# A change to a kernel

A Trainium2 kernel in raw Bass. Each change is traced through the code before it is run; then its result is given, and at the end why.

## The inputs

From the reference program:

~~~python
kernel_name = 'mk_adaln_d1_jaxref_r8_e971c3'
~~~

The reference program's inputs, by name, type and shape:

~~~text
L0_attn_x: float32 [1, 2048, 256]
L0_attn_w_qa: float32 [256, 96]
L0_attn_q_a_norm_w: float32 [96]
L0_attn_w_qb: float32 [96, 3072]
L0_attn_w_kva: float32 [256, 128]
L0_attn_kv_a_norm_w: float32 [64]
L0_attn_w_kvb: float32 [64, 4096]
L0_attn_w_o: float32 [2048, 256]
L0_ffn_w_gate: float32 [256, 8]
L0_ffn_wi_0: float32 [8, 256, 128]
L0_ffn_wi_1: float32 [8, 256, 128]
L0_ffn_wo: float32 [8, 128, 256]
L0_c: float32 [1, 256]
L0_wmod: float32 [256, 1536]
~~~

## The kernel

This version passes the check below. Parts that the changes do not touch are left out, as marked.

~~~python
import itertools
import math
from contextlib import ExitStack
import numpy as np
import concourse.bass as bass
import concourse.mybir as mybir
F32 = mybir.dt.float32
F32R = mybir.dt.float32r
BF16 = mybir.dt.bfloat16
F16 = mybir.dt.float16
U32 = mybir.dt.uint32
ACT = mybir.ActivationFunctionType
ALU = mybir.AluOpType
AXX = mybir.AxisListType.X
P = 128
S, D = 2048, 256
H, QL, KVL = 16, 96, 64
DN, DR, DV = 128, 64, 128
E, M = 8, 128
NT = S // P
NP = H // 2
KD = D // P
BT = 4
NB = NT // BT
BW = BT * P
SCALE = 1.0 / math.sqrt(DN + DR)
LN_EPS, RMS_EPS = 1e-5, 1e-6
# ... lines 28 to 34 stand in the diff
FIRST_UNIT = []
for _k, (_, _g, _) in enumerate(ITEMS):
    FIRST_UNIT.append(len(UNITS))
    UNITS += [(_k, 2 * _n, None) for _n in range(2 * _g)] + [(_k, BT * _g, 0), (_k, BT * _g + 2, 2)]
NU = len(UNITS)
FIRST_UNIT.append(NU)
CHUNKS = [(_k, _t, _c, BT if _c < _g else _t + 1) for _k, (_, _g, _) in enumerate(ITEMS) for _t in range(BT) for _c in range(_g + 1)]
NC = len(CHUNKS)
FIRST_CHUNK = [2 * u for u in FIRST_UNIT]
PT_RING, SHIFTS, Q_SLOTS, MAXIMA = 4, 4, 3, 4
AHEAD, PREP_AHEAD = 5, 6
# ... lines 46 to 52 stand in the diff
    PREP_ROUND[_p] = min([CHUNK_ROUND[FIRST_CHUNK[2 * _p]] - PREP_AHEAD] + [r - 4 for r in PREP_ROUND[_p + 1:_p + 2]])
ROUNDS = range(PREP_ROUND[0], NU + 2)
# ... lines 55 to 60 stand in the diff
assert len(SHIFT_AT) == len(ITEM_MAX_AT) == NI and len(PREP_AT) == 4 * len(PAIRS)
WORK_ORDER = []
for _r in ROUNDS:
    WORK_ORDER += [("max", c) for c in CHUNKS_AT[_r]]
    WORK_ORDER += [("shift", SHIFT_AT[_r])] if _r in SHIFT_AT else []
    WORK_ORDER += [("q", *PREP_AT[_r])] if _r in PREP_AT and PREP_AT[_r][1] < 3 else []
WORK = {w: n for n, w in enumerate(WORK_ORDER)}
def seen_by(n):
    use = WORK_ORDER[n]
    return {"max": "v", "shift": "a", "q": "va"}[use[0]] if use[0] != "q" or use[2] < 2 else ""
SEEN = {e: [0, *itertools.accumulate(e in seen_by(n) for n in range(len(WORK_ORDER)))] for e in "av"}
def live(u, half):
    d = UNITS[u][2]
    return 0 if d is None else (d + half) * P
def seed_on_vector(u):
    return UNITS[u][2] == 2
OPS = [0, *itertools.accumulate(1 if d is None else 2 for _, _, d in UNITS)]
SEEDS = {e: [0, *itertools.accumulate(seed_on_vector(u) == (e == "v") for u in range(NU))] for e in "av"}
ENDS = [0, *itertools.accumulate(d is not None for _, _, d in UNITS)]
def adaln_block_kernel(nc, x, w_qa, q_norm, w_qb, w_kva, kv_norm, w_kvb, w_o, w_gate, wi_0, wi_1, wo, c, wmod,
                       cos_t, sin_t, cos_k, sin_k, out):
    stack = ExitStack()
    def sb(scope, name, shape, dt=F32):
        return scope.enter_context(nc.sbuf_tensor(name, shape, dt))
    def sem(name):
        return stack.enter_context(nc.semaphore(name))
    with stack:
        pair0, pair1 = (stack.enter_context(nc.psum_tensor(f"pair{n}", [P, 2, BW], F32)) for n in range(2))
        bank = [pair[:, half, :] for pair in (pair0, pair1) for half in range(2)]
        bank += [stack.enter_context(nc.psum_tensor(f"bank{n}", [P, BW], F32)) for n in range(4, 8)]
        lat = sb(stack, "lat", [P, NT, H * KVL])
        w_vo = sb(stack, "w_vo", [P, NP, D])
        rowsum = sb(stack, "rowsum", [P, NT, H])
        ident = sb(stack, "ident", [P, P])
        gates = sb(stack, "gates", [P, 2, D])
# ... lines 96 to 108 left out
        wq_dram = nc.dram_tensor("wq_parts", (2, NP, QL, 3 * P), F32, kind="Internal").ap()
# ... lines 110 to 113 left out
def prepare(nc, sb, sem, k):
    bank, lat, ident, modc, gates, neg_half = k["bank"], k["lat"], k["ident"], k["modc"], k["gates"], k["neg_half"]
# ... lines 116 to 118 left out
    with ExitStack() as own:
# ... lines 120 to 135 left out
        wq_hi = sb(own, "wq_hi", [QL, NP, 3 * P], F32R)
        wq_lo = sb(own, "wq_lo", [QL, NP, 3 * P], F32R)
# ... lines 138 to 187 left out
        with nc.Block() as block:
            @block.sync
            def _(sp):
                sp.dma_start(wqb, k["w_qb"].rearrange("p (h n) -> p h n", h=H)).then_inc(ld_qb, 16)
                for kd in range(KD):
                    sp.dma_start(ccol[:, kd:kd + 1], k["c"][0, kd * P:kd * P + P].rearrange("(p a) -> p a", a=1)).then_inc(ld_c, 16)
                sp.dma_start(qnw[:, :], k["q_norm"].rearrange("(p a) -> p a", a=1)).then_inc(ld_qb, 16)
                sp.dma_start(wm, k["wmod"].rearrange("(k p) n -> p k n", p=P)).then_inc(ld_mod, 16)
                sp.dma_start(wa[:, :, 0:QL], k["w_qa"].rearrange("(k p) n -> p k n", p=P)).then_inc(ld_a, 16)
                sp.dma_start(wa[:, :, QL:], k["w_kva"].rearrange("(k p) n -> p k n", p=P)).then_inc(ld_a, 16)
                sp.dma_start(wov, k["w_o"].rearrange("(h p) n -> p h n", p=P)).then_inc(ld_o, 16)
                sp.wait_ge(wqh_ok, 4 + len(moves))
                sp.wait_ge(wql_ok, 4 + len(moves))
                for part, w in enumerate((wq_hi, wq_lo)):
                    raw = w[:, :, :].bitcast(F32)
                    sp.dma_start(wq_dram[part, 0:NP].rearrange("g p n -> p g n"), raw).then_inc(wq_out, 16)
                sp.wait_ge(wq_out, 32)
            @block.gpsimd
            def _(pool):
                pool.memset(ident[:, :], 0.0).then_inc(consts, 1)
                pool.memset(ident16[:, :], 0.0).then_inc(consts, 1)
                pool.memset(mask16[:, :], 0.0).then_inc(consts, 1)
                pool.memset(neg_half[:, :], -0.5).then_inc(consts, 1)
                pool.memset(values[:, :, 2 * KVL:], 1.0).then_inc(consts, 1)
                pool.wait_ge(consts, 5)
                for m in (ident, ident16):
                    pool.affine_select(out=m[:, :], in_=m[:, :], compare_op=ALU.not_equal, fill=1.0, base=0,
                                       pattern=[[-1, P]], channel_multiplier=1).then_inc(consts, 1)
                pool.affine_select(out=mask16[:, :], in_=mask16[:, :], compare_op=ALU.is_ge, fill=MASKED, base=0,
# ... lines 217 to 223 stand in the diff
                                       op=ALU.pow).then_inc(rms_ok, 1)
                    pool.wait_ge(kk_v, b * 12 + 12)
                    pool.tensor_tensor(out=kk[:, :, KVL:KVL + DR], in0=kk[:, :, KVL:KVL + DR], in1=krot[:, :, :],
                                       op=ALU.add).then_inc(kk_ok, 1)
                    pool.wait_ge(kk_a, b * (3 * BT) + 3 * BT)
                    vb = values[:, bass.ds(b * BT, BT), :]
                    pool.tensor_copy(vb[:, :, KVL:2 * KVL], kk[:, :, 0:KVL]).then_inc(vh_ok, 1)
                    pool.wait_ge(vh_ok, b + 1)
                    pool.tensor_tensor(out=vb[:, :, 0:KVL], in0=kk[:, :, 0:KVL], in1=vb[:, :, KVL:2 * KVL],
                                       op=ALU.subtract).then_inc(vl_ok, 1)
            @block.scalar
            def _(act):
                act.dma_start(kvnw[:, :], k["kv_norm"].rearrange("(p a) -> p a", a=1)).then_inc(ld_kvb, 16)
                act.dma_start(wkvb, k["w_kvb"].rearrange("p (h n) -> p h n", h=H)).then_inc(ld_kvb, 16)
                act.dma_start(xs[:, :, :], k["x"].rearrange("a (t p) d -> p (a t) d", p=P)).then_inc(ld_x, 16)
                act.dma_start(ck[:, :, :], k["cos_k"].rearrange("(t p) n -> p t n", p=P)).then_inc(ld_rope, 16)
                act.dma_start(sk[:, :, :], k["sin_k"].rearrange("(t p) n -> p t n", p=P)).then_inc(ld_rope, 16)
                act.wait_ge(ld_c, 16 * KD)
                act.activation(csilu[:, :], ccol[:, :], ACT.Silu).then_inc(silu_c, 1)
                for n, (kind, g) in enumerate(groups):
                    if n % 2 == 0:
                        act.wait_ge(wt_mm, n + 1)
# ... lines 246 to 257 left out
                    for kd in range(KD):
                        act.wait_ge(xt_mm, b * KD + kd + 1)
                        act.activation(ht[:, kd, :], bank[kd][:, :], ACT.Identity, scale=modc[:, 1, kd:kd + 1],
                                       bias=modc[:, 0, kd:kd + 1]).then_inc(ht_ok, 1)
                def turn(b, last):
                    for t in range(BT):
                        act.wait_ge(a_mm, b * BT + t + 1)
                        of = bank[2 + t][:, :]
                        for n, (a, w) in enumerate(((0, QL), (QL, KVL))):
                            act.activation(junk[:, t, a:a + w], of[:, a:a + w], ACT.Square, scale=1.0 / math.sqrt(w),
                                           accum_out=ms[:, t, n:n + 1]).then_inc(ms_ok, 1)
                    act.wait_ge(rms_ok, b + 1)
                    for t in range(BT):
                        of = bank[2 + t][:, :]
                        act.wait_ge(kk_v, b * (3 * BT) + 3 * t + 3)
                        act.activation(qn[:, t, :], of[:, 0:QL], ACT.Copy, scale=rms[:, t, 0:1]).then_inc(kk_a, 1)
                        for at in (0, KVL + DR):
                            act.activation(kk[:, t, at:at + KVL], of[:, QL:QL + KVL], ACT.Copy,
                                           scale=rms[:, t, 1:2]).then_inc(kk_a, 1)
                    if not last:
                        normed(b + 1)
                    for n, (hi, _) in enumerate(kt):
# ... lines 280 to 286 stand in the diff
            def _(dve):
                dve.sem_inc(lo_ok, 3)
                dve.wait_ge(ld_kvb, 32)
                dve.tensor_scalar(wkvb, wkvb, kvnw[:, :], None, ALU.mult).then_inc(wscaled, 1)
                dve.wait_ge(ld_qb, 32)
                dve.tensor_scalar(wqb, wqb, qnw[:, :], SCALE, ALU.mult, ALU.mult).then_inc(wscaled, 1)
                dve.wait_ge(silu_c, 1)
                for kd in range(KD):
                    dve.tensor_copy(crep[:, kd, :], csilu[:, kd:kd + 1].to_broadcast([P, P])).then_inc(crep_ok, 1)
                for n, (kind, g) in enumerate(groups):
                    if n % 2 == 1:
                        dve.wait_ge(wt_mm, n + 1)
                        to, of = group_out(kind, g)
                        dve.tensor_copy(to, of).then_inc(wt_v, 1)
                dve.wait_ge(ld_x, 16)
                for t in range(NT):
                    dve.bn_stats(stats[:, t, :], xs[:, t, :]).then_inc(st_ok, 1)
                dve.wait_ge(st_ok, NT)
                for t in range(NT):
                    dve.bn_aggr(mv[:, t, :], stats[:, t, :]).then_inc(mv_ok, 1)
                dve.wait_ge(mv_ok, NT)
                dve.tensor_scalar(rstd[:, :], mv[:, :, 1], LN_EPS, None, ALU.add).then_inc(var_ok, 1)
# ... lines 309 to 337 left out
                for n in range(NP // 2):
# ... lines 339 to 345 left out
                                          mv[:, bass.ds(b * BT + t, 1), 0:1].rearrange("p a n -> p (a n)"),
                                          rstd[:, bass.ds(b * BT + t, 1)], ALU.subtract, ALU.mult).then_inc(xn_ok, 1)
                def turn(b, last):
                    if not last:
                        dve.wait_ge(xt_mm, b * KD + KD)
                        dve.memset(turnstile[:, :], 0.0)
                        normalise(b + 1)
                    dve.wait_ge(ms_ok, b * 2 * BT + 2 * BT)
                    dve.tensor_scalar(rms[:, :, :], ms[:, :, :], RMS_EPS, None, ALU.add).then_inc(mse_ok, 1)
                    for t in range(BT):
                        rope = bank[2 + t][:, QL + KVL:QL + KVL + DR]
                        ckt = ck[:, bass.ds(b * BT + t, 1), :].rearrange("p a n -> p (a n)")
                        skt = sk[:, bass.ds(b * BT + t, 1), :].rearrange("p a n -> p (a n)").rearrange("p (i e) -> p i e", e=2)
                        dve.tensor_tensor(out=kk[:, t, KVL:KVL + DR], in0=rope, in1=ckt, op=ALU.mult).then_inc(kk_v, 1)
                        swapped = rope.rearrange("p (i e) -> p i e", e=2)
                        to = krot[:, t, :].rearrange("p (i e) -> p i e", e=2)
                        for e in range(2):
                            dve.tensor_tensor(out=to[:, :, e], in0=swapped[:, :, 1 - e], in1=skt[:, :, e],
                                              op=ALU.mult).then_inc(kk_v, 1)
                    for n, (hi, lo) in enumerate(kt):
                        dve.wait_ge(hi_ok, b * 3 + n + 1)
                        dve.tensor_tensor(out=block_of(lo, n, b), in0=product_of(n), in1=block_of(hi, n, b).bitcast(F32),
# ... lines 368 to 374 stand in the diff
            def _(pe):
                pe.wait_ge(consts, 8)
                pe.wait_ge(wscaled, 1)
                for kind, g in groups:
                    n, step, rows, of = {"q": (g, 4, QL, wqb), "k": (4 + g, 8, KVL, wkvb), "v": (6 + g, 8, KVL, wkvb)}[kind]
                    at = DN if kind == "v" else 0
                    if kind == "q":
                        pe.wait_ge(wscaled, 2)
                    for j in range(step):
                        last = pe.transpose(bank[n][:, j * (BW // step):j * (BW // step) + rows],
                                            of[:, step * g + j, at:at + P], ident[0:rows, 0:rows])
                    last.then_inc(wt_mm, 1)
                pe.wait_ge(wt_a, 4)
                pe.wait_ge(wt_v, 4)
                for g in range(2):
                    for j in range(8):
                        last = pe.matmul(bank[g][0:QL, j * KVL:j * KVL + KVL], wqb_t[:, 8 * g + j, :], wk_t[:, 8 * g + j, :],
                                         start=True, stop=True)
                    last.then_inc(abs_mm, 1)
                pe.wait_ge(ld_mod, 16)
                pe.wait_ge(silu_c, 1)
                for j, part in enumerate((0, 1, 3, 4)):
# ... lines 397 to 409 left out
                for n in range(NP // 2):
# ... lines 411 to 416 left out
                pe.wait_ge(vo_ok, NP // 2)
# ... lines 418 to 420 left out
                    for kd in range(KD):
                        for t in range(BT):
                            last = pe.transpose(bank[kd][:, t * P:t * P + P], xn[:, t, kd * P:kd * P + P], ident[:, :])
                        last.then_inc(xt_mm, 1)
                def turn(b, last_turn):
                    pe.wait_ge(ht_ok, b * KD + KD)
                    for t in range(BT):
                        for kd in range(KD):
                            last = pe.matmul(bank[2 + t][:, 0:QL + KVL + DR], ht[:, kd, t * P:t * P + P], wa[:, kd, :],
                                             start=(kd == 0), stop=(kd == KD - 1))
                        last.then_inc(a_mm, 1)
                    if not last_turn:
                        flip(b + 1)
                    pe.wait_ge(kk_ok, b + 1)
                    pe.wait_ge(kk_a, b * (3 * BT) + 3 * BT)
                    for n, at in enumerate((0, KVL)):
                        pe.wait_ge(lo_ok, b * 3 + 3)
                        for t in range(BT):
                            last = pe.transpose(bank[6 + n][:, t * P:t * P + P], kk[:, t, at:at + P], ident[:, :])
                        last.then_inc(kk_mm, 1)
                    pe.wait_ge(lo_ok, b * 3 + (3 + 1))
                    for t in range(BT):
# ... lines 443 to 449 stand in the diff
    bank, lat, rowsum, ident, wq_dram, values = k["bank"], k["lat"], k["rowsum"], k["ident"], k["wq_dram"], k["values"]
    ident16, mask16 = k["ident16"], k["mask16"]
    kt_hi, kt_lo = (k["kt_a_hi"], k["kt_b_hi"]), (k["kt_a_lo"], k["kt_b_lo"])
    ql = (k["ql_hi"], k["ql_lo"])
    s_pair = [k["pair0"], k["pair1"]]
    o_bank, work_bank = bank[4:6], bank[6:8]
    with ExitStack() as own:
        wq = [sb(own, f"wq_pair_{p}", [QL, 3 * P], F32R) for p in ("hi", "lo")]
        turn_by = sb(own, "turn_by", [P, 2, 2, BW])
        q_hi = sb(own, "q_hi", [P, Q_SLOTS, 2, BW], F32R)
        q_lo = sb(own, "q_lo", [P, Q_SLOTS, 2, BW], F32R)
        qf = sb(own, "qf", [P, 2, BW])
        pt = sb(own, "pt", [P, PT_RING, 2, BW])
        pt_lo = sb(own, "pt_lo", [P, PT_RING, 2, BW], F16)
        shift = sb(own, "shift", [P, SHIFTS, BW])
        mx = k["gates"][:, 0, 0:MAXIMA * BT * NG].rearrange("p (m t g) -> p m t g", t=BT, g=NG)
        nmx = sb(own, "nmx", [P, 2, BT])
        spread = sb(own, "spread", [P, 2, BT, P], F32R)
        ones_r = sb(own, "ones_r", [P, P], F32R)
        wq_in = sem("wq_in")
        turn_in = [sem(f"turn_in_{n}") for n in range(2)]
        q_sum = sem("q_sum")
# ... lines 472 to 476 left out
        work_done = sem("work_done")
        work_seen = {e: sem(f"work_seen_{e}") for e in "av"}
        item_max = sem("item_max")
# ... lines 480 to 486 left out
        def wait_seen(eng, n):
            use = WORK_ORDER[n]
# ... lines 489 to 495 left out
        with nc.Block() as block:
            @block.sync
            def _(sp):
                weights_of = None
                weights_in = 0
                for p, (hp, g) in enumerate(PAIRS):
                    if hp != weights_of:
                        weights_of, weights_in = hp, weights_in + 1
                        if p > 0:
                            sp.wait_ge(work_done, WORK[("q", p - 1, 2)] + 1)
                        for part in range(2):
                            sp.dma_start(wq[part][:, :].bitcast(F32), wq_dram[part, hp]).then_inc(wq_in, 16)
                    if p > 1:
                        sp.wait_ge(q_sum, 2 * p - 2)
                    for n, name in enumerate(("cos_t", "sin_t")):
                        of = k[name].rearrange("d (j g p) -> d j g p", j=BT, g=NG)[:, :, g, :]
                        for half in range(2):
                            sp.dma_start(turn_by[half * DR:half * DR + DR, p % 2, n, :].rearrange("d (j p) -> d j p", j=BT),
                                         of).then_inc(turn_in[p % 2], 16)
                sp.wait_ge(wq_in, 32 * weights_in)
                for n in range(2):
                    sp.wait_ge(turn_in[n], 64 * (len(PAIRS) // 2))
# ... lines 518 to 600 left out
            def _(dve):
# ... lines 602 to 624 left out
                def maximum(c):
                    item, t, part, n = CHUNKS[c]
                    w = WORK[("max", c)]
                    dve.wait_ge(work_done, w + 1)
                    dve.tensor_reduce(out=mx[:, item % MAXIMA, t, part:part + 1], in_=work_of(w)[:, 0:n * P], axis=AXX,
                                      op=ALU.max).then_inc(work_seen["v"], 1)
                def item_shift(item):
                    g = ITEMS[item][1]
                    wait_seen(dve, WORK[("max", FIRST_CHUNK[item + 1] - 1)])
                    dve.tensor_reduce(out=nmx[:, item % 2, :], in_=mx[:, item % MAXIMA, :, 0:g + 1], axis=AXX, op=ALU.max,
                                      negate=True).then_inc(item_max, 1)
                    dve.wait_ge(item_max, item + 1)
                    if item > 1:
                        dve.wait_ge(work_done, WORK[("shift", item - 2)] + 1)
                    dve.tensor_tensor(out=spread[:, item % 2], in0=ident[:, :].unsqueeze(1).to_broadcast([P, BT, P]),
                                      in1=nmx[:, item % 2, :].unsqueeze(2).to_broadcast([P, BT, P]),
                                      op=ALU.mult).then_inc(spread_ok, 1)
                def seed(u):
                    item = UNITS[u][0]
                    dve.wait_ge(exp_done, OPS[u - 1])
                    wait_seen(dve, WORK[("shift", item)])
                    dve.tensor_copy(s_pair[u % 2][:, :, 2 * P:],
                                    shift[:, item % SHIFTS:item % SHIFTS + 1, 2 * P:].to_broadcast([P, 2, 2 * P])).then_inc(seeded["v"], 1)
                def evacuate(u):
                    item, _, d = UNITS[u]
                    hp, g, h = ITEMS[item]
                    of = o_bank[d // 2][:, :].rearrange("p (t m) -> p t m", t=2)
                    tiles = slice(BT * g + d, BT * g + d + 2)
                    head = 2 * hp + h
                    dve.wait_ge(pv_done, u + 1)
                    dve.tensor_reduce(out=lat[:, tiles, head * KVL:head * KVL + KVL],
                                      in_=of[:, :, 0:2 * KVL].rearrange("p t (a n) -> p t n a", a=2), axis=AXX,
                                      op=ALU.add).then_inc(o_seen, 1)
                    dve.tensor_copy(rowsum[:, tiles, head:head + 1], of[:, :, 2 * KVL:2 * KVL + 1]).then_inc(o_seen, 1)
                for r in ROUNDS:
                    for c in CHUNKS_AT[r]:
                        maximum(c)
                    if r in ITEM_MAX_AT:
                        item_shift(ITEM_MAX_AT[r])
                    p, part = PREP_AT.get(r, (0, 4))
                    if part < 3:
                        query_turn(p, part)
                    if 0 <= r + 2 < NU and seed_on_vector(r + 2):
                        seed(r + 2)
                    if r >= 2 and UNITS[r - 2][2] is not None:
                        evacuate(r - 2)
            @block.tensor
            def _(pe):
                def query_products(p, part):
                    hp, g = PAIRS[p]
                    n = WORK[("q", p, part)]
                    if part == 0:
                        loads = 1 + sum(a[0] != b[0] for a, b in zip(PAIRS[:p], PAIRS[1:p + 1]))
                        pe.wait_ge(wq_in, 32 * loads)
                    if n >= 2:
                        wait_seen(pe, n - 2)
                    w = [wq[a][:, part * P:part * P + P] for a in range(2)]
                    x = [ql[a][:, g * BW:g * BW + BW] for a in range(2)]
                    for m, (a, b) in enumerate(((0, 0), (0, 1), (1, 0))):
                        last = pe.matmul(work_of(n)[:, :], w[a], x[b], start=(m == 0), stop=(m == 2))
                    last.then_inc(work_done, 1)
                def maximum(c):
                    item, t, part, n = CHUNKS[c]
                    _, g, h = ITEMS[item]
                    w = WORK[("max", c)]
                    wait_seen(pe, w - 2)
                    if c == FIRST_CHUNK[item]:
                        pe.wait_ge(q_hi_ok, item + 1)
                    cols = max(n * P, 2 * P)
                    to, diagonal = work_of(w), part == g
                    q = q_hi[:, item // 2 % Q_SLOTS, h, t * P:t * P + P]
                    last = pe.matmul(to[:, 0:cols], q, kt_hi[h][:, part * BW:part * BW + cols], start=True, stop=not diagonal)
                    if diagonal:
                        last = pe.matmul(to[:, (n - 1) * P:n * P], ident16[:, :], mask16[:, :], start=False, stop=True)
                    last.then_inc(work_done, 1)
# ... lines 700 to 725 left out
                    item, j, d = UNITS[u]
                    at = u % PT_RING
                    if u == FIRST_UNIT[item] and item > 0:
                        pe.wait_ge(o_seen, 4 * item)
                    for half in range(2):
                        pe.wait_ge(low_ok, OPS[u + 1] - (0 if d is None or half else 1))
                        for t in range(0 if d is None else d + half, BT):
                            to, col = o_bank[t // 2], (t % 2) * 2 * P
                            mine = slice(t * P, t * P + P)
                            end = d is not None and t == d + half
                            pe.matmul(to[:, col:col + 2 * KVL + 1], cut(pt[:, at, half, mine]), values[:, j + half, 0:2 * KVL + 1],
                                      start=(u == FIRST_UNIT[item] and half == 0 and t % 2 == 0), stop=False, skip_group_check=True)
                            last = pe.matmul(to[:, col + KVL:col + 2 * KVL + 1], pt_lo[:, at, half, mine],
                                             values[:, j + half, KVL:2 * KVL + 1], start=False, stop=end, skip_group_check=True)
                    last.then_inc(pv_done, 1)
                pe.wait_ge(consts_ok, 1)
                for pair in s_pair:
                    for half in range(2):
                        last = pe.matmul(pair[:, half, :], ones_r[:, :], kt_hi[0][:, 0:BW], start=True, stop=True)
                last.then_inc(opened, 1)
                for r in ROUNDS:
# ... lines 747 to 753 stand in the diff
                    p, part = PREP_AT.get(r, (0, 3))
                    if part < 3:
                        query_products(p, part)
                    if r >= 2:
                        weigh(r - 2)
def cut(a):
    return a.bitcast(BF16).rearrange("p (n e) -> p n e", e=2)[:, :, 1]
def experts(nc, sb, sem, k):
    bank, lat, rowsum, ident, gates = k["bank"], k["lat"], k["rowsum"], k["ident"], k["gates"]
    modc, neg_half, turnstile = k["modc"], k["neg_half"], k["turnstile"]
    up_bank = ((bank[0], bank[1]), (bank[6], bank[7]))
    down_bank, front_bank = bank[2:4], bank[4:6]
    with ExitStack() as own:
        xs = sb(own, "xs_again", [P, NT, D])
        w_vo = k["w_vo"]
        wvo_hi = sb(own, "wvo_hi", [P, NP, D], F32R)
        wvo_lo = sb(own, "wvo_lo", [P, NP, D], F32R)
        wi_hi = [sb(own, f"wi_{n}_hi", [P, KD, E, M], F32R) for n in range(2)]
        wi_lo = [sb(own, f"wi_{n}_lo", [P, KD, E, M], F32R) for n in range(2)]
        wo_hi = sb(own, "wo_hi", [P, E, D], F32R)
        wo_lo = sb(own, "wo_lo", [P, E, D], F32R)
# ... lines 775 to 778 left out
        lat_hi = sb(own, "lat_hi", [P, NP, P], F32R)
        lat_lo = sb(own, "lat_lo", [P, NP, P], F32R)
# ... lines 781 to 824 left out
        inner_ok = sem("inner_ok")
        inh_ok, inl_ok = sem("inh_ok"), sem("inl_ok")
        down_mm = sem("down_mm")
        down_read = sem("down_read")
        lat_slots = ((lat_hi, lat_lo), tuple(w[:, :, :].rearrange("p a (j n) -> p (a j) n", n=P) for w in (inner_hi, inner_lo)))
        def lat_slot(t, first):
            return lat_slots[t % 2 if first else 0]
        def att_bank(t, first):
            return down_bank[t % 2] if first else front_bank[0]
        PASSES = ((0, 0), (0, 1), (1, 0))
        front_tile = {e: e for e in range(BT)}
        NORM_AT = BT
        with nc.Block() as block:
            @block.sync
            def _(sp):
                sp.dma_start(xs[:, :, :], k["x"].rearrange("a (t p) d -> p (a t) d", p=P)).then_inc(dma["x2_in"], 16)
                for i, (n, kd) in enumerate(pieces):
                    if i == len(stage):
                        sp.wait_ge(w_lo, 1)
                        sp.dma_start(wo[:, :, :], k["wo"].rearrange("e p d -> p e d")).then_inc(dma["wo_in"], 16)
                    if i >= len(stage):
                        sp.wait_ge(w_lo, 2 + i - len(stage))
# ... lines 847 to 853 stand in the diff
            @block.gpsimd
            def _(pool):
                pool.iota(places[:, :], pattern=[[1, E]], base=0, channel_multiplier=0).then_inc(place_i, 1)
                pool.wait_ge(place_i, 1)
                pool.tensor_copy(placesf[:, :], places[:, :]).then_inc(place_f, 1)
                pool.memset(euler[:, :], math.e).then_inc(place_f, 1)
                def normalise_sums(f, t):
                    pool.wait_ge(flipped, f * (2 * BT) + (2 * t + 2))
                    tile = bass.ds(f * BT + t, 1)
                    pool.tensor_tensor(out=lat_n[:, t % 2], in0=lat[:, tile, :].rearrange("p a (h n) -> p (a h) n", h=H),
                                       in1=rden[:, tile, :].rearrange("p a h -> p (a h)").unsqueeze(2).to_broadcast([P, H, KVL]),
                                       op=ALU.mult).then_inc(latn_ok, 1)
                def turn(f, last):
                    for t in (2, 3):
                        normalise_sums(f, t)
                    pool.wait_ge(var2_ok, f + 1)
                    pool.tensor_tensor(out=rstd[:, :], in0=rstd[:, :], in1=neg_half[:, 0:BT], op=ALU.pow).then_inc(rstd2_ok, 1)
                    if not last:
                        for t in (0, 1):
                            normalise_sums(f + 1, t)
                    pool.wait_ge(gap_ok, f + 1)
                    pool.tensor_tensor(out=ratio[:, :], in0=euler[:, :], in1=gap[:, :], op=ALU.pow).then_inc(ratio_ok, 1)
                pool.wait_ge(place_f, 2)
                pool.wait_ge(rden_ok, 1)
# ... lines 878 to 884 stand in the diff
            def _(act):
                def flip_high(f, t, first=False):
                    if not first:
                        act.wait_ge(att_mm, f * BT + t)
                    elif t >= 2:
                        act.wait_ge(att_mm, t - 1)
                    for half in range(2):
                        act.wait_ge(flipped, f * (2 * BT) + (4 + 2 * t + half + 1))
                        act.activation(lat_slot(t, first)[0][:, 4 * half:4 * half + 4, :].rearrange("p j n -> p (j n)"),
                                       front_bank[half][:, :], ACT.Copy).then_inc(lath_ok, 1)
                def normed(f):
                    for kd in range(KD):
                        act.wait_ge(xt2_mm, f * KD + (kd + 1))
                        act.activation(ht[:, kd, :], front_bank[kd][:, :], ACT.Identity, scale=modc[:, 3, kd:kd + 1],
                                       bias=modc[:, 2, kd:kd + 1]).then_inc(ht2_ok, 1)
                def normed_high(f):
                    act.wait_ge(ht2_ok, f * KD + KD)
                    for kd in range(KD):
                        act.activation(ht_hi[:, kd, :], ht[:, kd, :], ACT.Copy).then_inc(hth_ok, 1)
                def expert_silu(b, e):
                    act.wait_ge(up_mm, b * E + (e + 1))
                    act.wait_ge(inl_ok, b * E + (e + 1))
# ... lines 907 to 915 left out
                            flip_high(f, front_tile[e])
                        if e == E - 2 and not last:
                            act.wait_ge(up_mm, b * E + E)
                            normed_high(f)
                        if e < E - 1:
                            expert_silu(b, e + 1)
                            expert_high(b, e + 1)
                        elif not last:
                            expert_silu(f, 0)
                            expert_high(f, 0)
                        if e == NORM_AT and not last:
                            normed(f)
                act.activation(wvo_hi[:, :, :], w_vo[:, :, :], ACT.Copy).then_inc(w_hi, 1)
                flip_high(0, 0, True)
                for i, (n, kd) in enumerate(pieces):
                    if i + 1 < BT:
                        flip_high(0, i + 1, True)
                    act.wait_ge(wi_in[i], 16)
                    act.activation(wi_hi[n][:, kd], stage[i % len(stage)], ACT.Copy).then_inc(w_hi, 1)
                normed(0)
                normed_high(0)
                act.wait_ge(whole_ok, 1)
# ... lines 938 to 944 stand in the diff
            def _(dve):
                def flip_low(f, t, first=False):
                    hi, lo = (w[:, :, :].rearrange("p j n -> p (j n)") for w in lat_slot(t, first))
                    for half in range(2):
                        at = slice(half * BW, half * BW + BW)
                        dve.wait_ge(lath_ok, f * (2 * BT) + (2 * t + half + 1))
                        dve.tensor_tensor(out=lo[:, at], in0=front_bank[half][:, :], in1=hi[:, at].bitcast(F32),
                                          op=ALU.subtract).then_inc(latl_ok, 1)
                def add_attention(f, t, first=False):
                    tile = xs[:, bass.ds(f * BT + t, 1), :].rearrange("p a d -> p (a d)")
                    dve.wait_ge(att_mm, f * BT + (t + 1))
                    dve.tensor_tensor(out=tile, in0=att_bank(t, first)[:, 0:D], in1=tile, op=ALU.add).then_inc(y_ok, 1)
                    dve.wait_ge(y_ok, f * BT + (t + 1))
                    dve.memset(turnstile[:, :], 0.0)
                    dve.bn_stats(stats[:, t, :], tile).then_inc(st2_ok, 1)
                def normalise(f):
                    dve.wait_ge(st2_ok, f * BT + BT)
                    dve.memset(turnstile[:, :], 0.0)
                    for t in range(BT):
                        dve.bn_aggr(mv[:, t, :], stats[:, t, :]).then_inc(mv2_ok, 1)
                    dve.wait_ge(mv2_ok, f * BT + BT)
                    dve.tensor_scalar(rstd[:, :], mv[:, :, 1], LN_EPS, None, ALU.add).then_inc(var2_ok, 1)
# ... lines 967 to 1051 left out
                    n, kd = pieces[i]
                    dve.wait_ge(w_hi, 2 + i)
                    dve.tensor_tensor(out=wi_lo[n][:, kd], in0=stage[i % len(stage)], in1=wi_hi[n][:, kd].bitcast(F32),
                                      op=ALU.subtract).then_inc(w_lo, 1)
                flip_low(0, 0, True)
                dve.wait_ge(dma["x2_in"], 16)
                for t in range(BT):
                    if t + 1 < BT:
                        flip_low(0, t + 1, True)
                    add_attention(0, t, True)
                    if t < len(pieces) - 1:
                        piece_low(t)
                piece_low(len(pieces) - 1)
                normalise(0)
                dve.wait_ge(dma["wo_in"], 16)
                dve.tensor_tensor(out=wo[:, :, :], in0=wo[:, :, :],
                                  in1=gates[:, 1:2, :].to_broadcast([P, E, D]), op=ALU.mult).then_inc(whole_ok, 1)
                normed_low(0)
                dve.wait_ge(w_hi, 2 + len(pieces))
                dve.tensor_tensor(out=wo_lo[:, :, :], in0=wo[:, :, :], in1=wo_hi[:, :, :].bitcast(F32),
                                  op=ALU.subtract).then_inc(w_lo, 1)
                dve.wait_ge(place_f, 2)
# ... lines 1074 to 1080 stand in the diff
            def _(pe):
                def flip(f, t, first=False):
                    pe.wait_ge(latn_ok, f * BT + (t + 1))
                    if t > 0 and first:
                        pe.wait_ge(lath_ok, 2 * t)
                        pe.wait_ge(latl_ok, 2 * t)
                    elif t > 0:
                        pe.wait_ge(y_ok, f * BT + t)
                    flat = lat_n[:, t % 2].rearrange("p h n -> p (h n)")
                    for half in range(2):
                        for j in range(4):
                            at = (4 * half + j) * P
                            last = pe.transpose(front_bank[half][:, j * P:j * P + P], flat[:, at:at + P], ident[:, :])
                        last.then_inc(flipped, 1)
                def project(f, t, first=False):
                    pe.wait_ge(lath_ok, f * (2 * BT) + (2 * t + 2))
                    pe.wait_ge(latl_ok, f * (2 * BT) + (2 * t + 2))
                    if first and t >= 2:
                        pe.wait_ge(y_ok, t - 1)
                    for g in range(NP):
                        for a, w in PASSES:
                            last = pe.matmul(att_bank(t, first)[:, 0:D], lat_slot(t, first)[a][:, g, :], (wvo_hi, wvo_lo)[w][:, g, :],
                                             start=(g == 0 and a == w), stop=(g == NP - 1 and a == 1))
# ... lines 1104 to 1148 left out
                            up(b, e + 1)
                        elif not last:
                            up(f, 0)
                        if e in front_tile and not last:
                            project(f, front_tile[e])
                        if e == NORM_AT + 1 and not last:
                            flip_normed(f)
                        down(b, e)
                        if e == E - 2 and not last:
                            gate(f)
                pe.sem_inc(flipped, 4)
                pe.sem_inc(down_mm, 2 * BT)
                flip(0, 0, True)
                for t in range(BT):
                    if t + 1 < BT:
                        flip(0, t + 1, True)
                    if t == 0:
                        pe.wait_ge(w_lo, 1)
                    project(0, t, True)
                flip_normed(0)
                pe.wait_ge(dma["wg_in"], 16)
                gate(0)
# ... lines 1171 to 1177 stand in the diff
         "L0_attn_w_kvb", "L0_attn_w_o", "L0_ffn_w_gate", "L0_ffn_wi_0", "L0_ffn_wi_1", "L0_ffn_wo", "L0_c", "L0_wmod"]
def rotary_tables():
    inv = (np.float32(1.0) / np.float32(10000.0) ** (np.arange(0, DR, 2, dtype=np.float32) / np.float32(DR))).astype(np.float32)
    freqs = np.outer(np.arange(S, dtype=np.float32), inv).astype(np.float32)
    emb = np.concatenate((freqs, freqs), -1)
    return np.cos(emb).astype(np.float32), np.sin(emb).astype(np.float32)
def kernel(**inputs):
    import concourse.bacc as bacc
    from concourse.bass_utils import run_bass_kernel_spmd
    nc = bacc.Bacc("TRN2", target_bir_lowering=False, num_devices=1)
    cos, sin = rotary_tables()
    signs = np.where(np.arange(DR) % 2 == 0, np.float32(-1), np.float32(1))
    grouped = [np.ascontiguousarray(t.reshape(BT, NG, P, DR).transpose(3, 1, 0, 2).reshape(DR, S)) for t in (cos, sin)]
    tables = {"rope_cos_by_feature": grouped[0], "rope_sin_by_feature": grouped[1],
              "rope_cos_by_token": cos, "rope_sin_by_token": sin * signs}
    arrays = {f"in_{n}": np.ascontiguousarray(inputs[n]) for n in NAMES} | tables
    args = [nc.dram_tensor(n, a.shape, mybir.dt.from_np(a.dtype), kind="ExternalInput").ap() for n, a in arrays.items()]
    out = nc.dram_tensor("out_0", (1, S, D), F32, kind="ExternalOutput").ap()
    adaln_block_kernel(nc, *args, out)
    result = run_bass_kernel_spmd(nc, [arrays], core_ids=[0])
    return result.results[0]["out_0"]
~~~

## The check

Each version is built for the chip and then run in the instruction-level simulator with its race detector on. The run must end, and the outputs must be finite and agree with the reference within bounds. A version can fail by a data race, a semaphore race, a deadlock, NaN or inf, wrong values, a read of memory that it has not written, or a refusal by the build. The simulator fills memory that was never written with NaN and refuses most reads of bytes that still belong to an earlier tile.

## Change 1, to the kernel above

~~~diff
--- before.py
+++ after.py
@@ -28,7 +28,7 @@
 MASKED = -1.0e30
 P_SCALE = 1024.0
 NG = NT // BT
-PAIRS = [(hp, g) for hp in range(NP) for g in (3, 1, 2, 0)]
+PAIRS = [(hp, g) for hp in range(NP) for g in ((3, 1, 2, 0) if hp else (0, 1, 2, 3))]
 ITEMS = [(hp, g, h) for hp, g in PAIRS for h in range(2)]
 NI = len(ITEMS)
 UNITS = []
@@ -46,7 +46,8 @@
 CHUNK_ROUND = [0] * NC
 for _c in reversed(range(NC)):
     _due = FIRST_UNIT[CHUNKS[_c][0]] - AHEAD
-    CHUNK_ROUND[_c] = _due if _c + 2 >= NC else min(_due, CHUNK_ROUND[_c + 1], CHUNK_ROUND[_c + 2] - 1)
+    _most = 3 if _c < FIRST_CHUNK[6] else 2
+    CHUNK_ROUND[_c] = _due if _c + _most >= NC else min(_due, CHUNK_ROUND[_c + 1], CHUNK_ROUND[_c + _most] - 1)
 SHIFT_ROUND = [FIRST_UNIT[i] - 3 for i in range(NI)]
 PREP_ROUND = [0] * len(PAIRS)
 for _p in reversed(range(len(PAIRS))):
@@ -55,6 +56,9 @@
 CHUNKS_AT = {r: [] for r in ROUNDS}
 for _c, _r in enumerate(CHUNK_ROUND):
     CHUNKS_AT[_r].append(_c)
+def chunks_at(r, half):
+    n = (len(CHUNKS_AT[r]) + 1) // 2
+    return CHUNKS_AT[r][n:] if half else CHUNKS_AT[r][:n]
 SHIFT_AT = {r: i for i, r in enumerate(SHIFT_ROUND)}
 PREP_AT = {r + n: (p, n) for p, r in enumerate(PREP_ROUND) for n in range(4)}
 ITEM_MAX_AT = {FIRST_UNIT[i] - AHEAD: i for i in range(NI)}
@@ -217,7 +221,7 @@
                                    pattern=[[-1, P]], channel_multiplier=1).then_inc(consts, 1)
                 pool.wait_ge(var_ok, 1)
                 pool.tensor_tensor(out=rstd[:, :], in0=rstd[:, :], in1=neg_half[:, :], op=ALU.pow).then_inc(rstd_ok, 1)
-                with pool.Fori(0, NB) as b:
+                for b in range(NB):
                     pool.wait_ge(mse_ok, b + 1)
                     pool.tensor_tensor(out=rms[:, :, :].rearrange("p t n -> p (t n)"),
                                        in0=rms[:, :, :].rearrange("p t n -> p (t n)"), in1=neg_half[:, 0:2 * BT],
@@ -280,7 +284,7 @@
                         act.wait_ge(kk_mm, b * 3 + n + 1)
                         act.activation(block_of(hi, n, b), product_of(n), ACT.Copy).then_inc(hi_ok, 1)
                 normed(0)
-                with act.Fori(0, NB - 1) as b:
+                for b in range(NB - 1):
                     turn(b, False)
                 turn(NB - 1, True)
             @block.vector
@@ -368,7 +372,7 @@
                                           op=ALU.subtract).then_inc(lo_ok, 1)
                 dve.wait_ge(rstd_ok, 1)
                 normalise(0)
-                with dve.Fori(0, NB - 1) as b:
+                for b in range(NB - 1):
                     turn(b, False)
                 turn(NB - 1, True)
             @block.tensor
@@ -443,7 +447,7 @@
                         last = pe.transpose(bank[6][0:QL, t * P:t * P + P], qn[:, t, :], ident[:, :])
                     last.then_inc(kk_mm, 1)
                 flip(0)
-                with pe.Fori(0, NB - 1) as b:
+                for b in range(NB - 1):
                     turn(b, False)
                 turn(NB - 1, True)
 def attend(nc, sb, sem, k):
@@ -747,7 +751,7 @@
                     for half in range(2):
                         if 0 <= r < NU:
                             scores(r, half)
-                        for c in CHUNKS_AT[r][half:half + 1]:
+                        for c in chunks_at(r, half):
                             maximum(c)
                     if r in SHIFT_AT:
                         shift_rows(SHIFT_AT[r])
@@ -847,7 +851,7 @@
                     sp.dma_start(stage[i % len(stage)], k[f"wi_{n}"].rearrange("e (k p) m -> k p e m", p=P)[kd]).then_inc(wi_in[i], 16)
                 sp.dma_start(wg[:, :, :], k["w_gate"].rearrange("(k p) e -> p k e", p=P)).then_inc(dma["wg_in"], 16)
                 rows = k["out"].rearrange("a (t p) d -> p (a t) d", p=P)
-                with sp.Fori(0, NB) as b:
+                for b in range(NB):
                     sp.wait_ge(down_read, b * (BT * E) + (BT + BT * E))
                     sp.dma_start(rows[:, bass.ds(b * BT, BT), :], xs[:, bass.ds(b * BT, BT), :]).then_inc(dma["out_ok"], 16)
                 sp.wait_ge(dma["out_ok"], 16 * NB)
@@ -878,7 +882,7 @@
                 for t in (0, 1):
                     normalise_sums(0, t)
                 pool.wait_ge(rden_ok, 2)
-                with pool.Fori(0, NB - 1) as f:
+                for f in range(NB - 1):
                     turn(f, False)
                 turn(NB - 1, True)
             @block.scalar
@@ -938,7 +942,7 @@
                 act.activation(wo_hi[:, :, :], wo[:, :, :], ACT.Copy).then_inc(w_hi, 1)
                 expert_silu(0, 0)
                 expert_high(0, 0)
-                with act.Fori(0, NB - 1) as b:
+                for b in range(NB - 1):
                     turn(b, False)
                 turn(NB - 1, True)
             @block.vector
@@ -1074,7 +1078,7 @@
                 choose(0)
                 expert_inner(0, 0)
                 expert_low(0, 0)
-                with dve.Fori(0, NB - 1) as b:
+                for b in range(NB - 1):
                     turn(b, False)
                 turn(NB - 1, True)
             @block.tensor
@@ -1171,7 +1175,7 @@
                 pe.wait_ge(w_lo, 1 + len(pieces))
                 up(0, 0)
                 pe.wait_ge(w_lo, 2 + len(pieces))
-                with pe.Fori(0, NB - 1) as b:
+                for b in range(NB - 1):
                     turn(b, False)
                 turn(NB - 1, True)
 NAMES = ["L0_attn_x", "L0_attn_w_qa", "L0_attn_q_a_norm_w", "L0_attn_w_qb", "L0_attn_w_kva", "L0_attn_kv_a_norm_w",
~~~

### Trace

1. The hunks, in order.
 - `PAIRS`: for `hp` 0 the groups run 0,1,2,3 instead of 3,1,2,0. Every derived table moves: `ITEMS`, `UNITS`, `CHUNKS`, rounds, `WORK`, `SEEDS`.
 - `CHUNK_ROUND`: up to three chunks per round while `_c < FIRST_CHUNK[6]`, else two.
 - `chunks_at(r, half)`: new splitter of a round's chunks over the two score halves.
 - Nine `Fori` loops become Python `for` loops (pool, act, dve, pe in `prepare`; sp, pool, act, dve, pe in `experts`).
 - The PE loop of `attend` uses `chunks_at` instead of `CHUNKS_AT[r][half:half + 1]`, over the work banks 6 and 7.

2. The tables by hand. Items have `2g+2` units, so `FIRST_UNIT` = 0,2,4,8,12,18,24,32,40,48,56,60,64,70,76,78,80. `FIRST_CHUNK` is twice that, and an item has `4(g+1)` chunks, so `[2 * u for u in FIRST_UNIT]` still agrees: item 2 starts at chunk 8, item 6 at 48. At `hp` 1 and later the units have the same numbers as before.

3. Chunk rounds, computed backwards. Item 16 is due at 75 and takes 68..75; items 15 to 12 are pushed to 66, 64, 58 and 52 as first rounds; items 11, 10, 9, 8, 7, 6 start at 48, 44, 36, 28, 20, 12. Chunk 47 has `min(13, CR[48]=12, CR[50]-1=12)` = 12, so round 12 holds 47,48,49. Then 44..46 fall in 11, 41..43 in 10, 38..40 in 9, 36 and 37 in 8, 33..35 in 7 (due 7), 30..32 in 6, 27..29 in 5, 24..26 in 4, 21..23 in 3, 18..20 in 2, 16 and 17 in 1, 13..15 in -1, 10..12 in -2, 7..9 in -3, 4..6 in -4, 1..3 in -5, and 0 in -6. Could a round hold four? `CHUNK_ROUND[_c + _most] - 1` forbids it.

4. Does the PE issue every chunk once and in `WORK_ORDER` order? For three, `n = (3 + 1) // 2` = 2: halves get two and one. For two it is 1 and 1, for one it is 1 and 0, for none both are empty. The order is preserved, and the old slices would have dropped the third. This closes on `CHUNKS_AT[r][n:] if half else CHUNKS_AT[r][:n]`.

5. Prep rounds: pair 8 at 62, 7 at 58, 6 at 46, 5 at 38, 4 at 22, 3 at 6, 2 at `min(4-6, 2)` = -2, 1 at `min(-3-6, -6)` = -9, 0 at `min(-6-6, -13)` = -13. Spacings are at least 4, so `len(PREP_AT) == 4 * len(PAIRS)` holds. Shift rounds `FIRST_UNIT[i] - 3` and item-max rounds are distinct. `ROUNDS` starts at -13, below every chunk round, so no key is missing.

6. Rings. `mx` has four slots: may chunks of item i+4 overwrite item i before `item_shift(i)` reads? Item 4 starts at round 4, item 0 is reduced at -5; item 5 at 8 against -3; item 6 at 12 against -1; item 7 at 20 against 3; item 8 at 28 against 7. The queue order and `wait_seen(dve, ...)` are kept, so nothing is overwritten early. `Q_SLOTS` = 3: pair 3 prepares from 6 on, and pair 0's scores end at round 3; pair 4 from 22 against 11; pair 5 from 38 against 23; pair 6 from 46 against 39. `shift`: item 4's rows come in round 9, item 0's last seed in round -1. All have room; the exact waits for freeing `q_hi` and `shift` are left out.

7. `item_shift(2)` in DVE round -1 waits for `WORK[("shift", 0)] + 1`, issued by PE in round -3. Item 3 in round 3 waits for shift 1 of round -1. No cycle there.

8. The new early access: units 0 and 1 are diagonal, so `seed(1)` runs on DVE in round -1 with `dve.wait_ge(exp_done, OPS[u - 1])`, which is `OPS[0]` = 0 and orders nothing. Previously the first DVE seed was unit 7. Could the copy into `s_pair[1]` meet the opening matmuls on banks 2 and 3? `wait_seen(dve, WORK[("shift", item)])` follows: shift 0 is a PE product of round -3, after `last.then_inc(opened, 1)` in program order; the Trainium skill's TensorE page states matmuls start and complete in program order. ACT reads that product only after it completes and then signals. The opening products are therefore complete before the seed. The same page set states on PSUM that engine writes leave `has_written` alone, so the opened bits still let scores add to the seed.

9. The first accumulation: unit 0 has d = 0. Half 0 covers t = 0..3 with start at t = 0 and 2, one per bank 4 and 5; half 1 covers 1..3; unit 1 covers t = 2,3 then 3. Each t ends at its diagonal. `evacuate(0)` and `evacuate(1)` give four increments, and weigh(2) in PE round 4 waits for `4 * item` = 4, from DVE rounds 2 and 3. This closes.

10. Work banks with three chunks. In round 4, chunk 26 waits for chunk 24 of the same round, which DVE reads with no wait beyond `work_done`; DVE round 3 ended on weigh(1) of PE round 3. Progress holds. The subtler place: in round 9 chunk 39 has w-2 = `("q", 3, 2)`, and in round 10 chunk 42 has w-2 = shift 4; both now wait before `scores(r, 1)`, where the second chunk formerly waited after it. Would the reader of those products need `scores(r, 1)` first? For the DVE reading, `query_turn` of round 8 comes before round 9, so no. For shift 4 the reader is ACT, whose loop is left out. The copy belongs to round 9, and it must precede the seed of unit 12, which runs in round 10; placed after round 9's exponentials it needs nothing of round 10. A cycle would need ACT to hold it until after round 10's exponentials; no printed line shows this.

11. Query loads: `loads` counts changes of `hp` in `PAIRS`, still every four pairs, and `weights_of` in sync follows the same list. `turn_by` alternates by `p % 2` and takes g from the pair; four DMAs of 16 make the 64 per pair. The final `64 * (len(PAIRS) // 2)` is unchanged.

12. The unrolled loops. Trips are 0..2 then `turn(NB - 1, True)`, or 0..3; each wait is an expression in b that takes the same values. `bass.ds` with plain integers is already used by `turn(NB - 1, True)` and `normalise(0)`. The out DMAs reach 64 = `16 * NB`. Is a same-engine dependency lost with the branch? The read-after-write places keep their own semaphores, such as `pool.wait_ge(vh_ok, b + 1)`, and the `turnstile` memsets stay. The bodies take b or f as a parameter, so no late-bound name changes meaning. Lines 309 to 337 and 967 to 1051 are left out.

13. Space and operands: no tensor is added or resized, and no operand changes engine or memory. Results land by `tiles` and `head` from the item, so a new group order writes the same cells of `lat` and `rowsum`.

14. Weighing: no printed line fails. The riskiest new access is the DVE seed of unit 1 in `s_pair[1]`, closed by `wait_seen(dve, WORK[("shift", item)])`. The remaining doubt is a deadlock through ACT's hidden order against the earlier second chunk, then a first-unit special case in ACT. The forecast is a pass.

Verdict before the run: it passes the check (chance of passing: 77 in 100).

### Result

The version passed the check. It also gave the right result on a Trainium2 chip.

## Why change 1 passed

A near version failed with a data race:

~~~text
RaceCondition: Single-core race (core 0)
READ(gates) without proper synchronization with prior op WRITE(gates) which is DVE instruction #161, but this READ is only synchronized with DVE instructions through #160.
Prior Instruction I-4329 : DVE TensorReduce wait:S[work_done]>=10 out=[dt.float32@gates_set+8:[[512, 128], [1, 1]]] in=[dt.float32@bank7_set:[[512, 128], [1, 384]]] op=AluOpType.max axis=AxisListType.X  update:S[work_seen_v]++1
Current Instruction I-4331 : DVE TensorReduce wait:S[work_seen_v]>=7 out=[dt.float32@nmx_set:[[8, 128], [1, 4]]] in=[dt.float32@gates_set:[[512, 128], [4, 4], [1, 1]]] op=AluOpType.max axis=AxisListType.X negate=True  update:S[item_max]++1
~~~

From that version to this one:

~~~diff
--- before.py
+++ after.py
@@ -57,4 +57,7 @@
 for _c, _r in enumerate(CHUNK_ROUND):
     CHUNKS_AT[_r].append(_c)
+def chunks_at(r, half):
+    n = (len(CHUNKS_AT[r]) + 1) // 2
+    return CHUNKS_AT[r][n:] if half else CHUNKS_AT[r][:n]
 SHIFT_AT = {r: i for i, r in enumerate(SHIFT_ROUND)}
 PREP_AT = {r + n: (p, n) for p, r in enumerate(PREP_ROUND) for n in range(4)}
@@ -63,5 +66,5 @@
 WORK_ORDER = []
 for _r in ROUNDS:
-    WORK_ORDER += [("max", c) for half in range(2) for c in CHUNKS_AT[_r][half::2]]
+    WORK_ORDER += [("max", c) for c in CHUNKS_AT[_r]]
     WORK_ORDER += [("shift", SHIFT_AT[_r])] if _r in SHIFT_AT else []
     WORK_ORDER += [("q", *PREP_AT[_r])] if _r in PREP_AT and PREP_AT[_r][1] < 3 else []
@@ -659,7 +662,6 @@
                     dve.tensor_copy(rowsum[:, tiles, head:head + 1], of[:, :, 2 * KVL:2 * KVL + 1]).then_inc(o_seen, 1)
                 for r in ROUNDS:
-                    for half in range(2):
-                        for c in CHUNKS_AT[r][half::2]:
-                            maximum(c)
+                    for c in CHUNKS_AT[r]:
+                        maximum(c)
                     if r in ITEM_MAX_AT:
                         item_shift(ITEM_MAX_AT[r])
@@ -750,5 +752,5 @@
                         if 0 <= r < NU:
                             scores(r, half)
-                        for c in CHUNKS_AT[r][half::2]:
+                        for c in chunks_at(r, half):
                             maximum(c)
                     if r in SHIFT_AT:
~~~

The easy place to break is the item maximum. `item_shift` waits `wait_seen(dve, WORK[("max", FIRST_CHUNK[item + 1] - 1)])`, which counts DVE reads up to the item's last chunk. That covers every chunk of the item only if its last chunk follows the others in `WORK_ORDER`. Here `("max", c) for c in CHUNKS_AT[_r]` keeps ascending order, and `chunks_at` gives PE the same order split two and one.

The near version used `CHUNKS_AT[_r][half::2]`. Round -5 holds chunks 1, 2, 3, so the order became 1, 3, 2. Six query products, then chunks 0, 1, 3, put chunk 2 tenth: the message's `S[work_done]>=10`. It is item 0, t = 2, 384 columns, written at `gates_set+8`. Four query parts and chunks 0, 1, 3 make `S[work_seen_v]>=7`, so the eighth DVE increment, that of chunk 2, lay outside the wait. I-4331 read `gates` unordered against I-4329.

The rule comes from the message and the Trainium skill's VectorE page: neighbouring DVE instructions do not make a read-after-write safe without a semaphore. With rounds of at most two chunks, as in the kernel before the change, `[half::2]` and the plain order coincide; three chunks separate them.

The trace in hindsight. The forecast was right. Step 4 came near it: "The order is preserved" compares the PE order with `WORK_ORDER`, which the near version kept too; the property whose loss raced is the ascending order of the chunks in `WORK_ORDER` itself. Step 6 said "The queue order and `wait_seen(dve, ...)` are kept" for the `mx` ring, but did not tie the order to the last-chunk count in `item_shift`, which is the sharper risk. One reason in step 12 is too wide: "The bodies take b or f as a parameter" holds for the `turn` functions, but the pool loop of `prepare` and the sp loop of `experts` use `b` inline; they use it at once in each pass, so the conclusion stands. Steps 8 and 10 rested on ACT's left-out loop, and steps 6 and 12 had left-out lines too; the pass settles that no deadlock or race arises there in the simulator, and the chip run gave the right result.

To carry over. When a schedule change lets a round hold three pieces instead of two, check that a wait counted to an item's last piece still follows every other piece of that item in the issue order.
